# A change to a kernel

A Trainium2 kernel in raw Bass. Each change is traced through the code before it is run; then its result is given, and at the end why.

## The inputs

The reference program's inputs, by name, type and shape:

~~~text
x: float32 [4096, 256]
adj: int32 [4096, 4096]
L0_gnn_W_self: float32 [256, 256]
L0_gnn_b_self: float32 [256]
L0_gnn_W_nb: float32 [256, 256]
L0_gnn_b_nb: float32 [256]
L0_gnn_W_comb: float32 [512, 256]
L0_gnn_b_comb: float32 [256]
L0_ffn_Wg: float32 [256, 8]
L0_ffn_bg: float32 [8]
L0_ffn_W1: float32 [8, 256, 256]
L0_ffn_b1: float32 [8, 256]
L0_ffn_W2: float32 [8, 256, 256]
L0_ffn_b2: float32 [8, 256]
~~~

## The kernel

This version passes the check below. Parts that the changes do not touch are left out, as marked.

~~~python
from contextlib import ExitStack
import concourse.bass as bass
from concourse import mybir
ALU = mybir.AluOpType
ACT = mybir.ActivationFunctionType
AX = mybir.AxisListType
F32 = mybir.dt.float32
F16 = mybir.dt.float16
F8 = mybir.dt.float8e4
I32 = mybir.dt.int32
U32 = mybir.dt.uint32
RED = bass.bass_isa.ReduceOp
P = 128
Q = 32
G = P // Q
EPS = 1e-5
XS = 2.0 ** 11
def gnn_moe_kernel(nc, x, adj, W_self, b_self, W_nb, b_nb, W_comb, b_comb, Wg, bg, W1, b1, W2, b2, out):
    N, D = x.shape
    E, _, H = W1.shape
    NT = N // P
    B = 4
    NG = NT // B
    KT = D // P
    NQ = N // G
    TT = 2 * P
    CAP = N + TT
    ET = -(-((2 * N + E * (TT - 1)) // TT) // B) * B
    DUM = ET - 2 * N // TT
    RW = 2 * D + 2
    assert D == H == 2 * P and N % (G * P) == 0 and E == 8 and B == 4
    xs_dram = nc.dram_tensor("dispatched", (E * CAP + DUM * TT, RW), F16, kind="Internal").ap()
    yp_dram = nc.dram_tensor("pair_out", (2 * N + (E + DUM) * TT, D), F32, kind="Internal").ap()
    x_v = x.rearrange("(g k c e) d -> g k c (e d)", g=G, k=NG, c=Q, e=B)
    out_v = out.rearrange("(g k c e) d -> g k c (e d)", g=G, k=NG, c=Q, e=B)
    adj_v = adj.rearrange("(b k r e) (g j) -> k e g r b j", b=G, k=NG, r=Q, e=B, g=G)
    yp_v = yp_dram[0:2 * N, :].rearrange("(g k c e) d -> g k c (e d)", g=G, k=NG, c=Q, e=2 * B)
    with ExitStack() as ctx:
        def sb(name, shape, dt):
            return ctx.enter_context(nc.sbuf_tensor(name, shape, dt))
        def sem(name):
            return ctx.enter_context(nc.semaphore(name))
        bank = [ctx.enter_context(nc.psum_tensor(f"bank{i}", [P, 512], F32)) for i in range(8)]
# ... lines 44 to 52 left out
        rows = sb("rows", [P, NT * RW], F16)
        row16 = rows[:, :].rearrange("p (t d) -> p t d", t=NT)
        self_sb = rows[:, :].bitcast(F32).rearrange("p (t d) -> p t d", t=NT)
        z_flat = sb("z_flat", [P, NT * (D + 1)], F16)
        z_hi = z_flat[:, :].rearrange("p (t d) -> p t d", t=NT)
        z_lo = sb("z_lo", [P, NT, D], F16)
        stage = sb("stage", [P, 4, 2, NQ], I32)
        mask = sb("mask", [P, 2, G, NQ], F8)
        maskT = sb("maskT", [P, 4, G * NQ], F8)
        w12 = sb("w12", [P, E, 2, 2, KT, H], F16)
        wst = sb("wst", [P, 2, KT, H], F32)
        b1c = sb("b1c", [P, E, KT], F32)
# ... lines 65 to 75 left out
        iota8 = sb("iota8", [P, E], F32)
        region = sb("region", [P, E], F32)
        mhalf = sb("mhalf", [P, B], F32)
        pid = sb("pid", [P, NT, 2], I32)
        st6 = sb("st6", [P, 2, B, 6], F32)
        mv = sb("mv", [P, B, 2], F32)
        ve = sb("ve", [P, 2, NT], F32)
# ... lines 83 to 93 left out
        tidf = sb("tidf", [P, B, 2], F32)
        hot = sb("hot", [P, 2, B, E], F32)
        both = sb("both", [P, B, E], F16)
        base = sb("base", [P, B + 1, E], F16)
# ... lines 98 to 101 left out
        slot = sb("slot", [P, NT, 2], I32)
# ... lines 103 to 118 left out
        s12 = sb("s12", [P, 2], F32)
# ... lines 120 to 127 left out
        texp = sb("texp", [P, ET], F32)
        tjmp = sb("tjmp", [P, ET], F32)
        padf = sb("padf", [P, E], F32)
        tab = sb("tab", [P, 2, ET], I32)
        padrow = sb("padrow", [P, E], I32)
        enum = sb("enum", [P, 4, 2], I32)
        pad = sb("pad", [P, 2, 2 * D], F16)
        padn = sb("padn", [P, E + DUM, 2], I32)
        mask16 = mask[:, :, :, :].rearrange("p a b c -> p (a b c)").bitcast(F16)
        wf = mask16[:, 0:4 * KT * D].rearrange("p (q t n) -> p q t n", q=2, t=KT)
        hl = mask16[:, 4 * KT * D:4 * KT * D + 8 * D].rearrange("p (a n) -> p a n", a=4)
        b2_bc = z_flat[:, :].bitcast(F32)[:, 0:E * H].rearrange("p (e n) -> p e n", e=E)
        ring = stage[:, :, :, :].rearrange("p a b c -> p (a b c)").bitcast(F32)
        cuts = [0]
        def cut(n):
            cuts[0] += n
            assert cuts[0] <= 8 * NQ
            return ring[:, cuts[0] - n:cuts[0]]
# ... lines 146 to 149 left out
        cuts[0] = 0
        R = 4
        erow = cut(R * RW).bitcast(F16).rearrange("p (a s n) -> p a s n", a=R, s=2)
        ehid = cut(2 * TT * KT).rearrange("p (a t n) -> p a t n", a=2, t=KT)
        ehl = cut(2 * TT * KT).bitcast(F16).rearrange("p (a q t n) -> p a q t n", a=2, q=2, t=KT)
        exT = cut(2 * TT * KT).bitcast(F16).rearrange("p (a q n) -> p a (q n)", a=2, q=4)
        tio = cut(ET * E).rearrange("p (t e) -> p t e", t=ET)
# ... lines 157 to 160 left out
        ysb = self_sb[:, 0:2 * R, 0:D].rearrange("p (a s) n -> p a s n", s=2)
# ... lines 162 to 167 left out
        s_w, s_small, s_b12 = sem("weights_loaded"), sem("small_loaded"), sem("expert_biases_loaded")
        s_x = [sem("x0_loaded"), sem("x1_loaded"), sem("x2_loaded"), sem("x_rest_loaded")]
        s_iot, s_b2 = sem("table_iotas"), sem("b2_loaded")
        s_io, s_cst, s_idt, s_pad = sem("iotas"), sem("constants"), sem("identity"), sem("pad_rows")
# ... lines 172 to 181 left out
        s_xh2, s_hi2, s_lo2, s_tp2, s_xT2, s_lgp = (sem(n) for n in (
            "normalised2", "hi2", "lo2", "transposed2", "transposed2_copied", "logits_product"))
        s_lg = sem("logits")
        s_rc, s_both, s_sl, s_rkp, s_slot = (sem(n) for n in ("route_chain", "one_hots", "slot_chain", "ranks", "slots"))
        s_id, s_sc = sem("pair_numbers"), [sem("first_dispatched"), sem("second_dispatched")]
        s_ew, s_emx, s_emr, s_ech, s_es, s_et, s_eh, s_el = (sem(n) for n in (
            "expert_weights_loaded", "expert_max", "expert_max_all", "expert_chain", "expert_scales", "expert_scaled",
            "expert_hi", "expert_lo"))
        s_tot, s_tch, s_tab, s_padw, s_dum = (sem(n) for n in (
            "totals", "table_chain", "tables", "pads_written", "dummies_written"))
        s_wd, s_wx, s_wc, s_wm = sem("logit_gap"), sem("gap_exp"), sem("mix_chain"), sem("mix_weights")
        s_er = [sem(f"expert_rows_loaded{i}") for i in range(R)]
        s_etp, s_idc, s_exT, s_ehp, s_eg, s_ehi, s_elo, s_eyp, s_ey = (sem(n) for n in (
            "e_transposed", "e_numbers_copied", "e_transposed_copied", "e_hidden_product", "e_hidden", "e_hidden_hi", "e_hidden_lo",
            "e_out_product", "e_out"))
        s_ysc = [sem(f"outputs_scattered{i}") for i in range(R)]
        s_yl, s_o1, s_o2, s_out = [sem("pairs_loaded0"), sem("pairs_loaded1")], sem("first_added"), sem("second_added"), sem("out_written")
        class Chain:
            def __init__(self, eng, s, base):
                self.eng, self.s, self.base, self.n = eng, s, base, 0
            def __call__(self, ins):
                self.n += 1
                ins.then_inc(self.s, 1)
                self.eng.wait_ge(self.s, self.base + self.n)
        def flat(a, t):
            return a[:, at(t), :].rearrange("p o n -> p (o n)")
        def spread(a, n=B):
            return a[:, :].rearrange("p (o e) -> p o e", o=1).to_broadcast((P, n, E))
        def at(t, n=1):
            return slice(t, t + n) if isinstance(t, int) else bass.ds(t, n)
        def div(t, u, known, lag, n):
            return (known - lag) // n if known is not None else (B // n) * kreg[0] + (u - lag) // n
        kreg = [None]
        X1, NORM, LOGIT, SCORE, HOT, SLOT = 3, 4, 6, 9, 12, 15
        EMAX, ESCALE, ESPLIT = 4, 5, 6
        GATE_STEPS = NT + SLOT - B + 1
        def steps(eng, step, peel, end, total=None, tail=0):
            total = NT if total is None else total
            for t in range(B * peel):
                step(t, t, t)
            with eng.Fori(peel, total // B - tail) as k:
                kreg[0] = k
                for e in range(B):
                    step(B * k + e, e, None)
            for t in range(total - B * tail, end):
                step(t, t, t)
        def live(known, lag, total=None):
            total = NT if total is None else total
            return known is None or 0 <= known - lag < total
        def write_pads(eng, to, n, s):
            to = to.rearrange("(p s) n -> p s n", s=2)
            eng.dma_start(to[:, :, 0:2 * D], pad[:, :, :]).then_inc(s, 16)
            eng.dma_start(to[:, :, 2 * D:RW].bitcast(I32).rearrange("p s o -> p (s o)"), padn[:, n, :],
                          allow_slow_non_contiguous=True).then_inc(s, 16)
        def load_experts(eng, held, lags, t, u, known):
            kept = {j: r for j, r in held.get("tiles", {}).items() if u > 0}
            held["tiles"] = {}
            for lag in lags:
                if live(known, lag, ET):
                    held[lag] = kept.get(u - lag)
                    if held[lag] is None:
                        held[lag] = eng.value_load(tab[0:1, 1, at(t - lag)], min_val=0, max_val=E - 1)
                    kept[u - lag] = held[lag]
            held["tiles"] = {j: r for j, r in kept.items() if j > u - max(lags)}
        def apart(eng):
            eng.nop(nofuse=True)
        block = ctx.enter_context(nc.Block())
        @block.sync
        def _(sp):
            def load_x(k, s):
                for g in range(G):
                    sp.dma_start(x_sb[Q * g:Q * g + Q, B * k:B * k + B, :].rearrange("p e d -> p (e d)"),
                                 x_v[g, k]).then_inc(s, 16)
            load_x(0, s_x[0])
            for w, m in enumerate((W_self, W_nb)):
                sp.dma_start(wraw[:, w], m.rearrange("(t p) n -> p t n", p=P)).then_inc(s_w, 16)
            sp.dma_start(wraw[:, 2:4].rearrange("p w t n -> p (w t) n"),
                         W_comb.rearrange("(t p) n -> p t n", p=P)).then_inc(s_w, 16)
            for k in range(1, NG):
                load_x(k, s_x[min(k, 3)])
            def load_adj(t, u, known):
                for h in range(2):
                    s = 2 * (u % 2) + h
                    if known is None or known >= 2:
                        sp.wait_ge((s_mD, s_mA)[h], t - 1)
                    for g in range(G):
                        if known is not None:
                            src = adj_v[t // B, t % B, g]
                        else:
                            src = adj_v[bass.ds(kreg[0], 1), u, g].rearrange("o r b j -> (o r) b j")
                        sp.dma_start(stage[Q * g:Q * g + Q, s], src[:, 2 * h:2 * h + 2, :]).then_inc(s_adj[s], 16)
            sp.wait_ge(s_cp, 1)
            sp.wait_ge(s_wf, 2)
            steps(sp, load_adj, 1, NT)
            sp.wait_ge(s_pad, 2)
            sp.wait_ge(s_tab, 2)
            for e in range(E):
                row = sp.value_load(padrow[0:1, e:e + 1], min_val=0, max_val=E * CAP - TT)
                write_pads(sp, xs_dram[bass.ds(row, TT), :], e, s_padw)
            sp.wait_ge(s_padw, 32 * E)
            sp.wait_ge(s_dum, 32 * DUM)
            for c in range(2):
                sp.wait_ge(s_sc[c], 16 * NT)
            def load_rows(t, u, known):
                a = u % R
                if known is None or known >= R:
                    sp.wait_ge(s_etp, t - R + 1)
                    sp.wait_ge(s_idc, t - R + 1)
                    apart(sp)
                row = sp.value_load(tab[0:1, 0, at(t)], min_val=0, max_val=E * CAP + (DUM - 1) * TT)
                sp.dma_start(erow[:, a], xs_dram[bass.ds(row, TT), :].rearrange("(p s) n -> p s n", s=2)).then_inc(s_er[a], 16)
            steps(sp, load_rows, 1, ET, ET)
            for a in range(R):
                sp.wait_ge(s_ysc[a], 32 * (ET // R))
            def load_pairs(k, par, first):
                if not first:
                    sp.wait_ge(s_o2, B * (k - 1))
                    apart(sp)
                for g in range(G):
                    src = yp_v[g, k] if first else yp_v[g, at(k)].rearrange("o c n -> (o c) n")
                    sp.dma_start(yin[Q * g:Q * g + Q, par].rearrange("p e k n -> p (e k n)"), src).then_inc(s_yl[par], 16)
            for k in range(2):
                load_pairs(k, k, True)
            with sp.Fori(1, NG // 2) as kk:
                for par in range(2):
                    load_pairs(2 * kk + par, par, False)
            sp.wait_ge(s_out, 16 * G * NG)
        @block.gpsimd
        def _(pool):
# ... lines 311 to 316 left out
            gp.iota(diff[:, :], [[1, P]], base=0, channel_multiplier=-1).then_inc(s_io, 1)
            gp.memset(mhalf[:, :], -0.5).then_inc(s_io, 1)
            small = dict(channel_multiplier=0, allow_small_or_imprecise_dtypes=True)
            gp.iota(iota8[:, :], [[1, E]], base=0, **small).then_inc(s_io, 1)
            gp.iota(region[:, :], [[CAP, E]], base=0, **small).then_inc(s_io, 1)
            for g in range(G):
                pool.wait_ge(s_io, 4 + g)
                gp.iota(pid[Q * g:Q * g + Q, :, :], [[2 * P, NG], [2, B], [1, 2]], base=2 * NQ * g,
                        channel_multiplier=2 * B).then_inc(s_io, 1)
            pool.wait_ge(s_io, 8)
            gp.memset(pad[:, :, :], 0.0).then_inc(s_pad, 1)
            gp.iota(padn[:, :, :], [[TT, E + DUM], [1, 2]], base=2 * N, channel_multiplier=2).then_inc(s_pad, 1)
            def rstd(k):
                pool.wait_ge(s_ve, k + 1)
                gp.tensor_tensor(rs[:, 0, B * k:B * k + B], ve[:, 0, B * k:B * k + B], mhalf[:, :], ALU.pow).then_inc(s_rs, 1)
            rstd(0)
            pool.wait_ge(s_fmx, 2)
            gp.partition_all_reduce(fmr[:, :], fmx[:, :], P, RED.absmax).then_inc(s_fmr, 1)
            for k in range(1, NG):
                rstd(k)
            for e in range(E):
                pool.dma_start(b1c[:, e, :], b1[e].rearrange("(t p) -> p t", p=P), allow_slow_non_contiguous=True).then_inc(s_b12, 16)
            pool.wait_ge(s_pad, 2)
            for q in range(DUM):
                write_pads(pool, xs_dram[E * CAP + q * TT:E * CAP + (q + 1) * TT, :], E + q, s_dum)
            def expert_load(k):
                if k:
                    pool.wait_ge(s_el, 2 * k)
                for w, m in enumerate((W1, W2)):
                    pool.dma_start(wst[:, w], m[k].rearrange("(t p) n -> p t n", p=P)).then_inc(s_ew, 16)
            def expert_max(k):
                pool.wait_ge(s_emx, k + 1)
                gp.partition_all_reduce(emr[:, :], emx[:, :], P, RED.absmax).then_inc(s_emr, 1)
            def expert_scale(k):
                pool.wait_ge(s_es, k + 1)
                for w in range(2):
                    gp.tensor_scalar(wst[:, w], wst[:, w], s12[:, w:w + 1], None, ALU.mult).then_inc(s_et, 1)
            def expert_split(k):
                pool.wait_ge(s_et, 2 * k + 2)
                for w in range(2):
                    gp.tensor_copy(w12[:, k, w, 0], wst[:, w]).then_inc(s_eh, 1)
                pool.wait_ge(s_eh, 2 * k + 2)
                for w in range(2):
                    gp.tensor_tensor(w12[:, k, w, 1], wst[:, w], w12[:, k, w, 0], ALU.subtract).then_inc(s_el, 1)
            def numbers(k, c):
                gp.tensor_copy(self_sb[:, B * k:B * k + B, D:D + 1].bitcast(I32), pid[:, B * k:B * k + B, c:c + 1]).then_inc(s_id, 1)
            def dispatch(k, c):
                if c == 0:
                    pool.wait_ge(s_lo2, B * k + B)
                    pool.wait_ge(s_hi2, B * k + B)
                    pool.wait_ge(s_slot, k + 1)
                else:
                    pool.wait_ge(s_sc[0], 16 * B * (k + 1))
                numbers(k, c)
                pool.wait_ge(s_id, 2 * k + c + 1)
                for t in range(B * k, B * k + B):
                    gp.indirect_dma_start(
                        out=xs_dram[:, :], out_offset=bass.IndirectOffsetOnAxis(ap=slot[:, t, c:c + 1], axis=0),
                        in_=self_sb[:, t, :].bitcast(F16), in_offset=None).then_inc(s_sc[c], 16)
            expert_load(0)
            for s in range(GATE_STEPS + 1):
                if 0 <= s - X1 < NT:
                    t = s - X1
                    pool.wait_ge(s_ve2, t + 1)
                    gp.tensor_tensor(rs[:, 1, t:t + 1], ve[:, 1, t:t + 1], mhalf[:, 0:1], ALU.pow).then_inc(s_rs2, 1)
                for lag, part in ((EMAX, expert_max), (ESCALE, expert_scale), (ESPLIT, expert_split)):
                    if 0 <= s - lag < NT and (s - lag) % B == 0:
                        part((s - lag) // B)
                        if part is expert_split and s - lag + B < NT:
                            expert_load((s - lag) // B + 1)
                if s == NT + X1:
                    pool.wait_ge(s_mm, NT)
                    gp.iota(q256[:, :, :], [[0, E], [TT, N // TT]], base=0, **small).then_inc(s_iot, 1)
                    gp.iota(tio[:, :, :], [[1, ET], [0, E]], base=0, **small).then_inc(s_iot, 1)
                    pool.dma_start(b2_bc[:, :, :].rearrange("p e n -> p (e n)"),
                                   b2.rearrange("(o e) n -> o (e n)", o=1).to_broadcast((P, E * H))).then_inc(s_b2, 16)
                if s >= SLOT and s % B == SLOT % B:
                    dispatch((s - SLOT) // B, 0)
                if s > SLOT and s % B == (SLOT + 1) % B:
                    dispatch((s - SLOT) // B, 1)
            def scatter(t, u, known):
                if live(known, 3, ET):
                    a = (u - 3) % R
                    pool.wait_ge(s_idc, t - 2)
                    pool.wait_ge(s_ey, t - 2)
                    apart(pool)
                    for s in range(2):
                        gp.indirect_dma_start(
                            out=yp_dram[:, :], out_offset=bass.IndirectOffsetOnAxis(ap=enum[:, a, s:s + 1], axis=0),
                            in_=ysb[:, a, s, :], in_offset=None).then_inc(s_ysc[a], 16)
                if live(known, 0, ET):
                    a = u % R
                    if known is None or known >= R:
                        pool.wait_ge(s_ysc[a], 32 * div(t, u, known, 0, R))
                    pool.wait_ge(s_er[a], 16 * (div(t, u, known, 0, R) + 1))
                    apart(pool)
                    gp.tensor_copy(enum[:, a, :], erow[:, a, :, 2 * D:RW].bitcast(I32).rearrange("p s o -> p (s o)")).then_inc(s_idc, 1)
            steps(pool, scatter, 1, ET + 3, ET)
        @block.scalar
        def _(act):
            sc = nc.scalar
# ... lines 418 to 438 left out
            def main_step(t, u, known):
# ... lines 440 to 447 left out
                if live(known, NORM):
                    act.wait_ge(s_xh2, t - NORM + 1)
                    sc.copy(row16[:, at(t - NORM), 0:D].rearrange("p o d -> p (o d)"), xh[:, (u - NORM) % 2, :]).then_inc(s_hi2, 1)
                if live(known, LOGIT):
                    act.wait_ge(s_tp2, t - LOGIT + 1)
                    if known is None or known - LOGIT >= 4:
                        act.wait_ge(s_lgp, t - LOGIT - 3)
                    sc.copy(xT[:, (u - LOGIT) % 4, :], tps[(u - LOGIT) % 2][:, :]).then_inc(s_xT2, 1)
            act.wait_ge(s_cst, 1)
            act.wait_ge(s_zp, NT)
            steps(act, main_step, 3, NT + LOGIT)
            act.wait_ge(s_wd, 1)
            sc.activation(wexp[:, :], wdif[:, :], ACT.Exp).then_inc(s_wx, 1)
            def expert_step(t, u, known):
                ex = act.value_load(tab[0:1, 1, at(t)], min_val=0, max_val=E - 1)
                if known is None or known >= 2:
                    act.wait_ge(s_elo, t - 1)
                for h in range(KT):
                    act.wait_ge(s_ehp, 2 * t + h + 1)
                    sc.activation(ehid[:, u % 2, h, :], hps[2 * (u % 2) + h][:, 0:TT], ACT.Gelu,
                                  bias=b1c[:, bass.ds(ex, 1), h], scale=sc1[:, bass.ds(ex, 1)]).then_inc(s_eg, 1)
                act.wait_ge(s_eg, 2 * t + 2)
                if known is None or known >= 2:
                    act.wait_ge(s_eyp, t - 1)
                sc.activation(ehl[:, u % 2, 0].rearrange("p t n -> p (t n)"), ehid[:, u % 2].rearrange("p t n -> p (t n)"),
                              ACT.Copy, scale=shs[:, bass.ds(ex, 1)]).then_inc(s_ehi, 1)
            act.wait_ge(s_tab, 2)
            act.wait_ge(s_b12, 16 * E)
            steps(act, expert_step, 1, ET, ET)
            with act.Fori(0, NG) as k:
                act.wait_ge(s_o2, B * k + B)
                for g in range(G):
                    act.dma_start(out_v[g, bass.ds(k, 1)].rearrange("o c n -> (o c) n"),
                                  x_sb[Q * g:Q * g + Q, bass.ds(B * k, B), :].rearrange("p e d -> p (e d)")).then_inc(s_out, 16)
        @block.vector
        def _(dve):
            v = nc.vector
            def stats_a(k):
                for e in range(B):
                    v.bn_stats(st6[:, 0, e, :], flat(x_sb, B * k + e)).then_inc(s_st, 1)
                dve.wait_ge(s_st, 2 * B * k + B)
                for e in range(B):
                    if e == 0:
                        apart(dve)
                    v.bn_aggr(mv[:, e, :], st6[:, 0, e, :]).then_inc(s_st, 1)
                dve.wait_ge(s_st, 2 * B * (k + 1))
                v.tensor_scalar(ve[:, 0, at(B * k, B)], mv[:, :, 1],
                                EPS, XS ** -2, ALU.add, ALU.mult).then_inc(s_ve, 1)
            def stats_b(k):
                dve.wait_ge(s_rs, k + 1)
                v.scalar_tensor_tensor(nbx[:, at(B * k, B)], mv[:, :, 0],
                                       -1.0, rs[:, 0, at(B * k, B)], ALU.mult, ALU.mult).then_inc(s_nb, 1)
            def powers(ch, out_, inv, mx):
                ch(v.tensor_scalar(mx, mx, 1e-30, None, ALU.max))
                ch(v.tensor_scalar(out_.bitcast(U32), mx.bitcast(U32), 0x7F800000, None, ALU.bitwise_and))
                ch(v.reciprocal(inv, out_))
# ... lines 504 to 564 left out
            def main_step(t, u, known):
# ... lines 566 to 601 left out
                if live(known, X1):
# ... lines 603 to 608 left out
                    dve.wait_ge(s_s2, 2 * j + 2)
                    v.tensor_scalar(ve[:, 1, at(j)], mv2[:, r, 1:2], EPS, XS ** -2, ALU.add, ALU.mult).then_inc(s_ve2, 1)
                if u % B == EMAX % B and live(known, EMAX):
                    expert_max(div(t, u, known, EMAX, B))
                if u % B == ESCALE % B and live(known, ESCALE):
                    expert_scales(div(t, u, known, ESCALE, B))
                if live(known, SCORE):
                    i = t - SCORE
                    dve.wait_ge(s_lgp, i + 1)
                    v.scalar_tensor_tensor(lg[:, (u - SCORE) % B, :], lbank[(u - SCORE) % 2][:, 0:E], scw[:, 3:4], bg_bc[:, :],
                                           ALU.mult, ALU.add).then_inc(s_lg, 1)
                if u % B == HOT % B and live(known, HOT):
                    choose(div(t, u, known, HOT, B))
                if u % B == SLOT % B and live(known, SLOT):
                    slots(div(t, u, known, SLOT, B))
            def expert_max(k):
                dve.wait_ge(s_ew, 32 * (k + 1))
                dve.wait_ge(s_b12, 16 * E)
                for w in range(2):
                    v.tensor_reduce(emx[:, w:w + 1], wst[:, w].rearrange("p t n -> p (t n)"), AX.X, ALU.max, apply_absolute_value=True)
                v.tensor_reduce(emx[:, 2:3], flat(b1c, k), AX.X, ALU.max, apply_absolute_value=True).then_inc(s_emx, 1)
            def expert_scales(k):
                dve.wait_ge(s_emr, k + 1)
                ch = Chain(dve, s_ech, 4 * k)
                v.tensor_copy(ecl[:, 0:2], emr[:, 0:2])
                ch(v.scalar_tensor_tensor(ecl[:, 2:3], emr[:, 0:1], float(D), emr[:, 2:3], ALU.mult, ALU.add))
                powers(ch, ep2[:, :], ein[:, :], ecl[:, :])
                v.tensor_scalar(sc1[:, at(k)], ep2[:, 0:1], 2.0 ** -14 / XS, None, ALU.mult)
                v.tensor_scalar(shs[:, at(k)], ein[:, 2:3], 2.0 ** 14, None, ALU.mult)
                v.scalar_tensor_tensor(sc2[:, at(k)], ep2[:, 2:3], 2.0 ** -28, ep2[:, 1:2], ALU.mult, ALU.mult)
                v.tensor_scalar(s12[:, :], ein[:, 0:2], 2.0 ** 14, None, ALU.mult).then_inc(s_es, 1)
            def choose(k):
                dve.wait_ge(s_lg, B * (k + 1))
                if not isinstance(k, int) or k:
                    dve.wait_ge(s_both, k)
                ch = Chain(dve, s_rc, HN * k)
                apart(dve)
                for b_ in range(B):
                    last = v.max(top[:, b_, :], lg[:, b_, :])
                ch(last)
                v.tensor_copy(m12[:, at(B * k, B), :], top[:, :, 0:2])
                for b_ in range(B):
                    last = v.max_index(tidx[:, b_, :], top[:, b_, :], lg[:, b_, :])
                ch(last)
                ch(v.tensor_copy(tidf[:, :, :], tidx[:, :, 0:2]))
                for c in range(2):
                    last = v.tensor_tensor(hot[:, c], spread(iota8), tidf[:, :, c:c + 1].to_broadcast((P, B, E)), ALU.is_equal)
                ch(last)
                ch(v.tensor_tensor(both[:, :, :], hot[:, 0], hot[:, 1], ALU.add))
                ch(v.tensor_copy(base[:, 0, :], base[:, B, :]))
                for b_ in range(B - 1):
                    ch(v.tensor_tensor(base[:, b_ + 1, :], base[:, b_, :], both[:, b_, :], ALU.add))
                v.tensor_tensor(base[:, B, :], base[:, B - 1, :], both[:, B - 1, :], ALU.add).then_inc(s_both, 1)
                assert ch.n == HN
            HN = 6 + B - 1
            def slots(k):
                dve.wait_ge(s_rkp, k + 1)
                ch = Chain(dve, s_sl, 3 * k)
                ch(v.tensor_tensor(rk[:, :, :], rbank[:, 0:B * E].rearrange("p (b e) -> p b e", b=B), spread(region), ALU.add))
                for c in range(2):
                    last = v.tensor_tensor(pick[:, c], hot[:, c], rk[:, :, :], ALU.mult)
                ch(last)
                ch(v.tensor_reduce(slotf[:, :, :], pick[:, :, :, :], AX.X, ALU.add))
                v.tensor_copy(slot[:, at(B * k, B), :].rearrange("p t c -> p c t"), slotf[:, :, :]).then_inc(s_slot, 1)
# ... lines 673 to 694 left out
            def expert_step(t, u, known):
                load_experts(dve, expert_of, (1, 3), t, u, known)
                if live(known, 0, ET):
                    dve.wait_ge(s_etp, t + 1)
                    if known is None or known >= 2:
                        dve.wait_ge(s_ehp, 2 * t - 2)
                    v.tensor_copy(exT[:, u % 2, :], etp16[u % 2]).then_inc(s_exT, 1)
                if live(known, 3, ET):
                    j, a, ex = t - 3, (u - 3) % R, expert_of[3]
                    dve.wait_ge(s_eyp, j + 1)
                    if known is None or known - 3 >= R:
                        dve.wait_ge(s_ysc[a], 32 * div(t, u, known, 3, R))
                    v.scalar_tensor_tensor(ysb[:, a, :, :], fold[(u - 3) % 2][:, :].rearrange("p (s n) -> p s n", s=2),
                                           sc2[:, bass.ds(ex, 1)], b2_bc[:, bass.ds(ex, 1), :].to_broadcast((P, 2, H)),
                                           ALU.mult, ALU.add).then_inc(s_ey, 1)
                if live(known, 1, ET):
                    j, r, ex = t - 1, (u - 1) % 2, expert_of[1]
                    dve.wait_ge(s_ehi, j + 1)
                    v.scalar_tensor_tensor(ehl[:, r, 1].rearrange("p t n -> p (t n)"), ehid[:, r].rearrange("p t n -> p (t n)"),
                                           shs[:, bass.ds(ex, 1)], ehl[:, r, 0].rearrange("p t n -> p (t n)"),
                                           ALU.mult, ALU.subtract).then_inc(s_elo, 1)
            dve.wait_ge(s_b2, 16)
            steps(dve, expert_step, 2, ET + 3, ET)
            def combine(k, kk, par):
                dve.wait_ge(s_yl[par], 16 * G * (kk + 1))
                for e in range(B):
                    t = B * k + e
                    v.scalar_tensor_tensor(flat(x_sb, t), yin[:, par, e, 0, :], wts[:, 0, at(t)], flat(x_sb, t), ALU.mult, ALU.add).then_inc(s_o1, 1)
                for e in range(B):
                    t = B * k + e
                    dve.wait_ge(s_o1, B * (k + 1))
                    v.scalar_tensor_tensor(flat(x_sb, t), yin[:, par, e, 1, :], wts[:, 1, at(t)], flat(x_sb, t), ALU.mult, ALU.add).then_inc(s_o2, 1)
# ... lines 727 to 731 left out
        def _(pe):
            mm = nc.tensor.matmul
            PARTS = ((0, 0), (1, 0), (0, 1))
# ... lines 735 to 779 left out
            def neighbours(u, half):
                n = NT // 2
                for i in range(n * half, n * half + n):
                    a = maskT8[u % 4][:, i // B, :, i % B]
                    mm(acc[u % 2][:, 0:D + 1], a, z_hi[:, i, :], start=(i == 0), stop=False)
                    last = mm(acc[u % 2][:, 0:D], a, z_lo[:, i, :], start=False, stop=(i == NT - 1))
                return last
# ... lines 787 to 831 left out
            def expert_step(t, u, known):
                load_experts(pe, expert_of, (1, 2), t, u, known)
                if live(known, 0, ET):
                    a = u % R
                    pe.wait_ge(s_er[a], 16 * (div(t, u, known, 0, R) + 1))
                    if known is None or known >= 2:
                        pe.wait_ge(s_exT, t - 1)
                    for q in range(2 * KT):
                        for s in range(2):
                            last = nc.tensor.transpose(etp16[u % 2][:, q * TT + s * P:q * TT + s * P + P],
                                                       erow[:, a, s, q * P:q * P + P], ident[:, :])
                    last.then_inc(s_etp, 1)
                if live(known, 1, ET):
                    j, r = t - 1, (u - 1) % 2
                    pe.wait_ge(s_exT, j + 1)
                    if known is None or known - 1 >= 2:
                        pe.wait_ge(s_eg, 2 * j - 2)
                    ex = expert_of[1]
                    for h in range(KT):
                        n = 0
                        for xp, wp in PARTS:
                            for kt in range(KT):
                                w = w12[:, bass.ds(ex, 1), 0, wp, kt, h * P:h * P + P].rearrange("p o n -> p (o n)")
                                last = mm(hps[2 * r + h][:, 0:TT], w, exT[:, r, (xp * KT + kt) * TT:(xp * KT + kt + 1) * TT],
                                          start=(n == 0), stop=(n == 3 * KT - 1))
                                n += 1
                        last.then_inc(s_ehp, 1)
                if live(known, 2, ET):
                    j, r = t - 2, (u - 2) % 2
                    ex = expert_of[2]
                    pe.wait_ge(s_elo, j + 1)
                    if known is None or known - 2 >= 2:
                        pe.wait_ge(s_ey, j - 1)
                    for s in range(2):
                        n = 0
                        for xp, wp in PARTS:
                            for kt in range(KT):
                                w = w12[:, bass.ds(ex, 1), 1, wp, kt, :].rearrange("p o n -> p (o n)")
                                last = mm(fold[r][:, s * H:s * H + H], ehl[:, r, xp, kt, s * P:s * P + P], w,
                                          start=(n == 0), stop=(n == 3 * KT - 1))
                                n += 1
                    last.then_inc(s_eyp, 1)
# ... lines 874 to 876 left out
_INS = ['x', 'adj', 'L0_gnn_W_self', 'L0_gnn_b_self', 'L0_gnn_W_nb', 'L0_gnn_b_nb', 'L0_gnn_W_comb', 'L0_gnn_b_comb',
        'L0_ffn_Wg', 'L0_ffn_bg', 'L0_ffn_W1', 'L0_ffn_b1', 'L0_ffn_W2', 'L0_ffn_b2']
def kernel(**inputs):
# ... lines 880 to 885 left out
    for name in _INS:
        a = _np.ascontiguousarray(inputs[name])
        arrays[f"in_{name}_dram"] = a
        args.append(nc.dram_tensor(f"in_{name}_dram", a.shape, _mybir.dt.from_np(a.dtype), kind="ExternalInput").ap())
    args.append(nc.dram_tensor("out_0_dram", inputs['x'].shape, _mybir.dt.float32, kind="ExternalOutput").ap())
# ... lines 891 to 894 left out
~~~

## The check

Each version is built for the chip and then run in the instruction-level simulator with its race detector on. The run must end, and the outputs must be finite and agree with the reference within bounds. A version can fail by a data race, a semaphore race, a deadlock, NaN or inf, wrong values, a read of memory that it has not written, or a refusal by the build. The simulator fills memory that was never written with NaN and refuses most reads of bytes that still belong to an earlier tile.

## Change 1, to the kernel above

~~~diff
--- before.py
+++ after.py
@@ -27,10 +27,10 @@
     CAP = N + TT
     ET = -(-((2 * N + E * (TT - 1)) // TT) // B) * B
     DUM = ET - 2 * N // TT
-    RW = 2 * D + 2
+    RW = 2 * D + 4
     assert D == H == 2 * P and N % (G * P) == 0 and E == 8 and B == 4
     xs_dram = nc.dram_tensor("dispatched", (E * CAP + DUM * TT, RW), F16, kind="Internal").ap()
-    yp_dram = nc.dram_tensor("pair_out", (2 * N + (E + DUM) * TT, D), F32, kind="Internal").ap()
+    yp_dram = nc.dram_tensor("pair_out", (2 * N, D), F32, kind="Internal").ap()
     x_v = x.rearrange("(g k c e) d -> g k c (e d)", g=G, k=NG, c=Q, e=B)
     out_v = out.rearrange("(g k c e) d -> g k c (e d)", g=G, k=NG, c=Q, e=B)
     adj_v = adj.rearrange("(b k r e) (g j) -> k e g r b j", b=G, k=NG, r=Q, e=B, g=G)
@@ -53,6 +53,7 @@
         rows = sb("rows", [P, NT * RW], F16)
         row16 = rows[:, :].rearrange("p (t d) -> p t d", t=NT)
         self_sb = rows[:, :].bitcast(F32).rearrange("p (t d) -> p t d", t=NT)
+        row32 = rows[:, :].bitcast(I32).rearrange("p (t d) -> p t d", t=NT)
         z_flat = sb("z_flat", [P, NT * (D + 1)], F16)
         z_hi = z_flat[:, :].rearrange("p (t d) -> p t d", t=NT)
         z_lo = sb("z_lo", [P, NT, D], F16)
@@ -76,7 +77,6 @@
         iota8 = sb("iota8", [P, E], F32)
         region = sb("region", [P, E], F32)
         mhalf = sb("mhalf", [P, B], F32)
-        pid = sb("pid", [P, NT, 2], I32)
         st6 = sb("st6", [P, 2, B, 6], F32)
         mv = sb("mv", [P, B, 2], F32)
         ve = sb("ve", [P, 2, NT], F32)
@@ -131,8 +131,8 @@
         tab = sb("tab", [P, 2, ET], I32)
         padrow = sb("padrow", [P, E], I32)
         enum = sb("enum", [P, 4, 2], I32)
-        pad = sb("pad", [P, 2, 2 * D], F16)
-        padn = sb("padn", [P, E + DUM, 2], I32)
+        pad = sb("pad", [P, 2, RW], F16)
+        pad32 = pad[:, :, :].rearrange("p s n -> p (s n)").bitcast(I32).rearrange("p (s n) -> p s n", s=2)
         mask16 = mask[:, :, :, :].rearrange("p a b c -> p (a b c)").bitcast(F16)
         wf = mask16[:, 0:4 * KT * D].rearrange("p (q t n) -> p q t n", q=2, t=KT)
         hl = mask16[:, 4 * KT * D:4 * KT * D + 8 * D].rearrange("p (a n) -> p a n", a=4)
@@ -150,6 +150,7 @@
         cuts[0] = 0
         R = 4
         erow = cut(R * RW).bitcast(F16).rearrange("p (a s n) -> p a s n", a=R, s=2)
+        erow32 = ring[:, 0:R * RW].bitcast(I32).rearrange("p (a s n) -> p a s n", a=R, s=2)
         ehid = cut(2 * TT * KT).rearrange("p (a t n) -> p a t n", a=2, t=KT)
         ehl = cut(2 * TT * KT).bitcast(F16).rearrange("p (a q t n) -> p a q t n", a=2, q=2, t=KT)
         exT = cut(2 * TT * KT).bitcast(F16).rearrange("p (a q n) -> p a (q n)", a=2, q=4)
@@ -183,9 +184,9 @@
             "normalised2", "hi2", "lo2", "transposed2", "transposed2_copied", "logits_product"))
         s_lg = sem("logits")
         s_rc, s_both, s_sl, s_rkp, s_slot = (sem(n) for n in ("route_chain", "one_hots", "slot_chain", "ranks", "slots"))
-        s_id, s_sc = sem("pair_numbers"), [sem("first_dispatched"), sem("second_dispatched")]
-        s_ew, s_emx, s_emr, s_ech, s_es, s_et, s_eh, s_el = (sem(n) for n in (
-            "expert_weights_loaded", "expert_max", "expert_max_all", "expert_chain", "expert_scales", "expert_scaled",
+        s_sc = sem("dispatched")
+        s_ew, s_emx, s_emr, s_ech, s_es, s_eh, s_el = (sem(n) for n in (
+            "expert_weights_loaded", "expert_max", "expert_max_all", "expert_chain", "expert_scales",
             "expert_hi", "expert_lo"))
         s_tot, s_tch, s_tab, s_padw, s_dum = (sem(n) for n in (
             "totals", "table_chain", "tables", "pads_written", "dummies_written"))
@@ -213,7 +214,7 @@
             return (known - lag) // n if known is not None else (B // n) * kreg[0] + (u - lag) // n
         kreg = [None]
         X1, NORM, LOGIT, SCORE, HOT, SLOT = 3, 4, 6, 9, 12, 15
-        EMAX, ESCALE, ESPLIT = 4, 5, 6
+        EMAX, ESCALE, ESPLIT = 1, 2, 3
         GATE_STEPS = NT + SLOT - B + 1
         def steps(eng, step, peel, end, total=None, tail=0):
             total = NT if total is None else total
@@ -228,11 +229,13 @@
         def live(known, lag, total=None):
             total = NT if total is None else total
             return known is None or 0 <= known - lag < total
-        def write_pads(eng, to, n, s):
-            to = to.rearrange("(p s) n -> p s n", s=2)
-            eng.dma_start(to[:, :, 0:2 * D], pad[:, :, :]).then_inc(s, 16)
-            eng.dma_start(to[:, :, 2 * D:RW].bitcast(I32).rearrange("p s o -> p (s o)"), padn[:, n, :],
-                          allow_slow_non_contiguous=True).then_inc(s, 16)
+        def write_pads(eng, experts):
+            eng.wait_ge(s_pad, 2)
+            eng.wait_ge(s_tab, 2)
+            for e in experts:
+                row = eng.value_load(padrow[0:1, e:e + 1], min_val=0, max_val=E * CAP - TT)
+                eng.dma_start(xs_dram[bass.ds(row, TT), :].rearrange("(p s) n -> p (s n)", s=2),
+                              pad[:, :, :].rearrange("p s n -> p (s n)")).then_inc(s_padw, 16)
         def load_experts(eng, held, lags, t, u, known):
             kept = {j: r for j, r in held.get("tiles", {}).items() if u > 0}
             held["tiles"] = {}
@@ -273,15 +276,10 @@
             sp.wait_ge(s_cp, 1)
             sp.wait_ge(s_wf, 2)
             steps(sp, load_adj, 1, NT)
-            sp.wait_ge(s_pad, 2)
-            sp.wait_ge(s_tab, 2)
-            for e in range(E):
-                row = sp.value_load(padrow[0:1, e:e + 1], min_val=0, max_val=E * CAP - TT)
-                write_pads(sp, xs_dram[bass.ds(row, TT), :], e, s_padw)
-            sp.wait_ge(s_padw, 32 * E)
-            sp.wait_ge(s_dum, 32 * DUM)
-            for c in range(2):
-                sp.wait_ge(s_sc[c], 16 * NT)
+            write_pads(sp, range(0, E, 2))
+            sp.wait_ge(s_padw, 16 * E)
+            sp.wait_ge(s_dum, 16 * DUM)
+            sp.wait_ge(s_sc, 16 * 2 * NT)
             def load_rows(t, u, known):
                 a = u % R
                 if known is None or known >= R:
@@ -321,11 +319,12 @@
             gp.iota(region[:, :], [[CAP, E]], base=0, **small).then_inc(s_io, 1)
             for g in range(G):
                 pool.wait_ge(s_io, 4 + g)
-                gp.iota(pid[Q * g:Q * g + Q, :, :], [[2 * P, NG], [2, B], [1, 2]], base=2 * NQ * g,
+                gp.iota(row32[Q * g:Q * g + Q, :, D:D + 1], [[2 * P, NG], [2, B], [0, 1]], base=2 * NQ * g,
                         channel_multiplier=2 * B).then_inc(s_io, 1)
             pool.wait_ge(s_io, 8)
             gp.memset(pad[:, :, :], 0.0).then_inc(s_pad, 1)
-            gp.iota(padn[:, :, :], [[TT, E + DUM], [1, 2]], base=2 * N, channel_multiplier=2).then_inc(s_pad, 1)
+            pool.wait_ge(s_pad, 1)
+            gp.iota(pad32[:, :, D:D + 1], [[1, 2], [0, 1]], base=2 * N, channel_multiplier=2).then_inc(s_pad, 1)
             def rstd(k):
                 pool.wait_ge(s_ve, k + 1)
                 gp.tensor_tensor(rs[:, 0, B * k:B * k + B], ve[:, 0, B * k:B * k + B], mhalf[:, :], ALU.pow).then_inc(s_rs, 1)
@@ -334,11 +333,11 @@
             gp.partition_all_reduce(fmr[:, :], fmx[:, :], P, RED.absmax).then_inc(s_fmr, 1)
             for k in range(1, NG):
                 rstd(k)
-            for e in range(E):
-                pool.dma_start(b1c[:, e, :], b1[e].rearrange("(t p) -> p t", p=P), allow_slow_non_contiguous=True).then_inc(s_b12, 16)
+            pool.dma_start(b1c[:, :, :], b1.rearrange("e (t p) -> p e t", p=P), allow_slow_non_contiguous=True).then_inc(s_b12, 16)
             pool.wait_ge(s_pad, 2)
             for q in range(DUM):
-                write_pads(pool, xs_dram[E * CAP + q * TT:E * CAP + (q + 1) * TT, :], E + q, s_dum)
+                pool.dma_start(xs_dram[E * CAP + q * TT:E * CAP + (q + 1) * TT, :].rearrange("(p s) n -> p (s n)", s=2),
+                               pad[:, :, :].rearrange("p s n -> p (s n)")).then_inc(s_dum, 16)
             def expert_load(k):
                 if k:
                     pool.wait_ge(s_el, 2 * k)
@@ -347,43 +346,25 @@
             def expert_max(k):
                 pool.wait_ge(s_emx, k + 1)
                 gp.partition_all_reduce(emr[:, :], emx[:, :], P, RED.absmax).then_inc(s_emr, 1)
-            def expert_scale(k):
-                pool.wait_ge(s_es, k + 1)
-                for w in range(2):
-                    gp.tensor_scalar(wst[:, w], wst[:, w], s12[:, w:w + 1], None, ALU.mult).then_inc(s_et, 1)
-            def expert_split(k):
-                pool.wait_ge(s_et, 2 * k + 2)
-                for w in range(2):
-                    gp.tensor_copy(w12[:, k, w, 0], wst[:, w]).then_inc(s_eh, 1)
-                pool.wait_ge(s_eh, 2 * k + 2)
-                for w in range(2):
-                    gp.tensor_tensor(w12[:, k, w, 1], wst[:, w], w12[:, k, w, 0], ALU.subtract).then_inc(s_el, 1)
-            def numbers(k, c):
-                gp.tensor_copy(self_sb[:, B * k:B * k + B, D:D + 1].bitcast(I32), pid[:, B * k:B * k + B, c:c + 1]).then_inc(s_id, 1)
-            def dispatch(k, c):
-                if c == 0:
-                    pool.wait_ge(s_lo2, B * k + B)
-                    pool.wait_ge(s_hi2, B * k + B)
-                    pool.wait_ge(s_slot, k + 1)
-                else:
-                    pool.wait_ge(s_sc[0], 16 * B * (k + 1))
-                numbers(k, c)
-                pool.wait_ge(s_id, 2 * k + c + 1)
+            def dispatch(k):
+                pool.wait_ge(s_lo2, B * k + B)
+                pool.wait_ge(s_hi2, B * k + B)
+                pool.wait_ge(s_slot, k + 1)
                 for t in range(B * k, B * k + B):
-                    gp.indirect_dma_start(
-                        out=xs_dram[:, :], out_offset=bass.IndirectOffsetOnAxis(ap=slot[:, t, c:c + 1], axis=0),
-                        in_=self_sb[:, t, :].bitcast(F16), in_offset=None).then_inc(s_sc[c], 16)
+                    for c in range(2):
+                        gp.indirect_dma_start(
+                            out=xs_dram[:, :], out_offset=bass.IndirectOffsetOnAxis(ap=slot[:, t, c:c + 1], axis=0),
+                            in_=self_sb[:, t, :].bitcast(F16), in_offset=None).then_inc(s_sc, 16)
             expert_load(0)
-            for s in range(GATE_STEPS + 1):
+            for s in range(GATE_STEPS):
                 if 0 <= s - X1 < NT:
                     t = s - X1
                     pool.wait_ge(s_ve2, t + 1)
                     gp.tensor_tensor(rs[:, 1, t:t + 1], ve[:, 1, t:t + 1], mhalf[:, 0:1], ALU.pow).then_inc(s_rs2, 1)
-                for lag, part in ((EMAX, expert_max), (ESCALE, expert_scale), (ESPLIT, expert_split)):
-                    if 0 <= s - lag < NT and (s - lag) % B == 0:
-                        part((s - lag) // B)
-                        if part is expert_split and s - lag + B < NT:
-                            expert_load((s - lag) // B + 1)
+                if 0 <= s - EMAX < NT and (s - EMAX) % B == 0:
+                    expert_max((s - EMAX) // B)
+                if 0 <= s - ESPLIT - 1 < NT - B and (s - ESPLIT - 1) % B == 0:
+                    expert_load((s - ESPLIT - 1) // B + 1)
                 if s == NT + X1:
                     pool.wait_ge(s_mm, NT)
                     gp.iota(q256[:, :, :], [[0, E], [TT, N // TT]], base=0, **small).then_inc(s_iot, 1)
@@ -391,27 +372,17 @@
                     pool.dma_start(b2_bc[:, :, :].rearrange("p e n -> p (e n)"),
                                    b2.rearrange("(o e) n -> o (e n)", o=1).to_broadcast((P, E * H))).then_inc(s_b2, 16)
                 if s >= SLOT and s % B == SLOT % B:
-                    dispatch((s - SLOT) // B, 0)
-                if s > SLOT and s % B == (SLOT + 1) % B:
-                    dispatch((s - SLOT) // B, 1)
+                    dispatch((s - SLOT) // B)
             def scatter(t, u, known):
-                if live(known, 3, ET):
-                    a = (u - 3) % R
-                    pool.wait_ge(s_idc, t - 2)
-                    pool.wait_ge(s_ey, t - 2)
-                    apart(pool)
-                    for s in range(2):
-                        gp.indirect_dma_start(
-                            out=yp_dram[:, :], out_offset=bass.IndirectOffsetOnAxis(ap=enum[:, a, s:s + 1], axis=0),
-                            in_=ysb[:, a, s, :], in_offset=None).then_inc(s_ysc[a], 16)
-                if live(known, 0, ET):
-                    a = u % R
-                    if known is None or known >= R:
-                        pool.wait_ge(s_ysc[a], 32 * div(t, u, known, 0, R))
-                    pool.wait_ge(s_er[a], 16 * (div(t, u, known, 0, R) + 1))
-                    apart(pool)
-                    gp.tensor_copy(enum[:, a, :], erow[:, a, :, 2 * D:RW].bitcast(I32).rearrange("p s o -> p (s o)")).then_inc(s_idc, 1)
-            steps(pool, scatter, 1, ET + 3, ET)
+                a = u % R
+                pool.wait_ge(s_idc, t + 1)
+                pool.wait_ge(s_ey, t + 1)
+                apart(pool)
+                for s in range(2):
+                    gp.indirect_dma_start(
+                        out=yp_dram[:, :], out_offset=bass.IndirectOffsetOnAxis(ap=enum[:, a, s:s + 1], axis=0),
+                        in_=ysb[:, a, s, :], in_offset=None, bounds_check=2 * N - 1, oob_is_err=False).then_inc(s_ysc[a], 16)
+            steps(pool, scatter, 1, ET, ET)
         @block.scalar
         def _(act):
             sc = nc.scalar
@@ -453,9 +424,17 @@
                     if known is None or known - LOGIT >= 4:
                         act.wait_ge(s_lgp, t - LOGIT - 3)
                     sc.copy(xT[:, (u - LOGIT) % 4, :], tps[(u - LOGIT) % 2][:, :]).then_inc(s_xT2, 1)
+                if u % B == ESPLIT % B and live(known, ESPLIT):
+                    expert_hi(div(t, u, known, ESPLIT, B))
+            def expert_hi(k):
+                act.wait_ge(s_es, k + 1)
+                for w in range(2):
+                    sc.activation(w12[:, at(k), w, 0].rearrange("p o t n -> p (o t n)"), wst[:, w].rearrange("p t n -> p (t n)"),
+                                  ACT.Copy, scale=s12[:, w:w + 1]).then_inc(s_eh, 1)
             act.wait_ge(s_cst, 1)
             act.wait_ge(s_zp, NT)
             steps(act, main_step, 3, NT + LOGIT)
+            write_pads(act, range(1, E, 2))
             act.wait_ge(s_wd, 1)
             sc.activation(wexp[:, :], wdif[:, :], ACT.Exp).then_inc(s_wx, 1)
             def expert_step(t, u, known):
@@ -612,6 +591,8 @@
                     expert_max(div(t, u, known, EMAX, B))
                 if u % B == ESCALE % B and live(known, ESCALE):
                     expert_scales(div(t, u, known, ESCALE, B))
+                if u % B == ESPLIT % B and live(known, ESPLIT):
+                    expert_lo(div(t, u, known, ESPLIT, B))
                 if live(known, SCORE):
                     i = t - SCORE
                     dve.wait_ge(s_lgp, i + 1)
@@ -637,6 +618,13 @@
                 v.tensor_scalar(shs[:, at(k)], ein[:, 2:3], 2.0 ** 14, None, ALU.mult)
                 v.scalar_tensor_tensor(sc2[:, at(k)], ep2[:, 2:3], 2.0 ** -28, ep2[:, 1:2], ALU.mult, ALU.mult)
                 v.tensor_scalar(s12[:, :], ein[:, 0:2], 2.0 ** 14, None, ALU.mult).then_inc(s_es, 1)
+            def expert_lo(k):
+                dve.wait_ge(s_eh, 2 * k + 2)
+                for w in range(2):
+                    v.scalar_tensor_tensor(w12[:, at(k), w, 1].rearrange("p o t n -> p (o t n)"),
+                                           wst[:, w].rearrange("p t n -> p (t n)"), s12[:, w:w + 1],
+                                           w12[:, at(k), w, 0].rearrange("p o t n -> p (o t n)"),
+                                           ALU.mult, ALU.subtract).then_inc(s_el, 1)
             def choose(k):
                 dve.wait_ge(s_lg, B * (k + 1))
                 if not isinstance(k, int) or k:
@@ -651,6 +639,7 @@
                     last = v.max_index(tidx[:, b_, :], top[:, b_, :], lg[:, b_, :])
                 ch(last)
                 ch(v.tensor_copy(tidf[:, :, :], tidx[:, :, 0:2]))
+                v.tensor_copy(row32[:, at(B * k, B), D + 1:D + 2], tidf[:, :, 0:1])
                 for c in range(2):
                     last = v.tensor_tensor(hot[:, c], spread(iota8), tidf[:, :, c:c + 1].to_broadcast((P, B, E)), ALU.is_equal)
                 ch(last)
@@ -713,6 +702,11 @@
                     v.scalar_tensor_tensor(ehl[:, r, 1].rearrange("p t n -> p (t n)"), ehid[:, r].rearrange("p t n -> p (t n)"),
                                            shs[:, bass.ds(ex, 1)], ehl[:, r, 0].rearrange("p t n -> p (t n)"),
                                            ALU.mult, ALU.subtract).then_inc(s_elo, 1)
+                    a = (u - 1) % R
+                    if known is None or known - 1 >= R:
+                        dve.wait_ge(s_ysc[a], 32 * div(t, u, known, 1, R))
+                    v.scalar_tensor_tensor(enum[:, a, :], erow32[:, a, :, D + 1], texp[:, at(j)], erow32[:, a, :, D],
+                                           ALU.not_equal, ALU.add).then_inc(s_idc, 1)
             dve.wait_ge(s_b2, 16)
             steps(dve, expert_step, 2, ET + 3, ET)
             def combine(k, kk, par):
~~~

### Trace

1. The hunks in order.
 - Sizes: `RW` becomes 2D+4; `yp_dram` shrinks to 2N rows.
 - `row32`, an I32 view of `rows`, is added; `pid` goes.
 - `pad` takes full rows, `pad32` views it; `padn` goes.
 - `erow32` views the start of `ring`.
 - `s_sc` becomes one semaphore; `s_id` and `s_et` go. EMAX, ESCALE, ESPLIT become 1, 2, 3.
 - `write_pads` is rewritten, one DMA per expert, shared by SP and ACT on `s_padw`; SP's waits are rescaled.
 - Pool: iotas into `row32` and `pad32`; one DMA for `b1c` on `s_b12`; one DMA per dummy tile on `s_dum`; scale/split parts removed; `dispatch` merged; `scatter` loses its copy and gains a bounds check.
 - ACT: `expert_hi`, `write_pads(act, ...)`.
 - DVE: `expert_lo`, a copy into `row32`, and `enum` computed in `expert_step`.

2. Sizes. The Pool gate loop handles E = 8 experts at one per B = 4 steps over NT, so NT = 32, N = 4096, NQ = 1024. With D = 256, RW = 516, so a row is 258 words: 256 of data, word 256 the number, word 257 the expert. `rows` grows by 32·2·2 = 128 bytes and `pad` by 16; `pid` (256) and `padn` (128) go. Net space falls. The visible expert ring cuts are 4·516 + 3·1024 + 40·8 = 5456 words of 8192. `erow32 = ring[:, 0:R * RW]` covers exactly the first cut, 2064 words, viewed as 4·2·258. The views agree.

3. Pair numbers. `gp.iota(row32[Q * g:Q * g + Q, :, D:D + 1], [[2 * P, NG], [2, B], [0, 1]], base=2 * NQ * g, channel_multiplier=2 * B)` yields 2·(NQ·g + 128k + 4c + e), twice the token number under `x_v`. For g = 1, k = 0, c = 1, e = 2 it is 2048 + 8 + 4 = 2060, token 1030. Count per partition is 8·4 = 32, matching the 32 columns. The waits 4+g and then 8 still count four earlier and four new increments, and `pool.wait_ge(s_io, 8)` precedes every dispatch.

4. Are pad rows initialised before use? The memset increments `s_pad` to 1, the added `pool.wait_ge(s_pad, 1)` orders the iota, which brings it to 2, and both pad writers wait for 2. Pad numbers run from 2N = 8192 to 8447; plus 0 or 1 all exceed `bounds_check=2 * N - 1`, so with `oob_is_err=False` the scatter is meant to drop them.

5. Pad semaphores. SP writes experts 0, 2, 4, 6, ACT 1, 3, 5, 7: eight DMAs at 16 give 128 = `16 * E`. Dummies: ET = 40, DUM = 8, eight DMAs give 128 = `16 * DUM`. Dispatch: 2·32 DMAs at 16 give 1024 = `16 * 2 * NT`. All three are waits for the full total, so no partial count can satisfy them early.

6. The `b1c` load. Before: `for e in range(E): pool.dma_start(b1c[:, e, :], ...).then_inc(s_b12, 16)`, eight DMAs, total 128. After: `pool.dma_start(b1c[:, :, :], b1.rearrange("e (t p) -> p e t", p=P), ...).then_inc(s_b12, 16)`, one DMA, total 16. Shapes agree: [128, 8, 2] on both sides.
 Which lines wait on it? DVE `expert_max` has `dve.wait_ge(s_b12, 16 * E)`, ACT has `act.wait_ge(s_b12, 16 * E)`. Neither line is in any hunk: the DVE hunks around it start at the `ESCALE` call and at `shs`, the ACT hunk ends at `expert_step`. So both still ask for 128.
 Could another increment supply the missing 112? The only printed increment of `s_b12` is this one. In the passing version the eight DMAs summed to exactly the 128 that guards the whole of `b1c`; the name is `expert_biases_loaded`. Could a single DMA deliver more? The load's own `then_inc(s_b12, 16)` asks for 16, and the Trainium skill's DMA page says that for a DMA issued from GpSimd all 16 engines post a +1, so the single load ends at 16.

7. When is the wait met? DVE runs `steps` over `main_step`. At t = 1, `u % B == EMAX % B` is 1 == 1 and `live(1, 1)` is true, so `expert_max(div(1, 1, 1, 1, 4))` runs with k = 0. `dve.wait_ge(s_ew, 32)` passes: `expert_load(0)` issues two DMAs, 32 in all, and with k = 0 has no wait of its own. Then `s_b12 >= 128` with a value of 16. DVE stops there for ever, unless an earlier wait already held it.
 Consequence: `s_emx` stays 0, so Pool at s = 1, `(s - EMAX) % B == 0`, halts in `expert_max(0)` on `pool.wait_ge(s_emx, 1)`. No dispatch is reached. SP's table wait `s_tab` cannot be met, and ACT's `expert_hi` at t = 3 waits on `s_es`, which DVE increments only after `expert_max`.

8. Remaining places, briefly. Does splitting the weights read `s12` in time? ACT waits `s_es` k+1, then writes the high half from `wst`; DVE waits `s_eh` 2k+2 and writes the low half, incrementing `s_el` twice; Pool reloads `wst` after `s_el` 2k. The order is DVE → ACT → DVE → Pool, closed on both sides.
 `row32[:, ..., D + 1:D + 2]` is written by DVE after the chained `tidf` copy and before `s_slot` of the same group, which Pool awaits; later chain instructions on the FIFO engine follow it.
 `enum` is written after `s_ehi` j+1, which follows the tile's transposes and hence its row load; reuse is held by `s_ysc[a]` at 32·((j)//4), for j = 4 a value of 32, two scatters. Its operands are I32, an F32 `[P, 1]` scalar and I32, and numbers up to 8448 are below 2^24, so exact in the fp32 ALU.
 ACT now waits `s_tab` before `s_wd`; whether the table lines come before the `s_wx` wait lies in lines 673 to 694, left out. It is not needed for the finding.

9. Weighing. No printed line before the stall shows an unordered access or an illegal operand: the early new accesses are Pool's iotas, `pad` memset, `b1c` load and dummy writes, taken up in steps 3 to 6. The `s_b12` shortfall holds on every schedule, at DVE's second main step, and stops Pool, then the rest. The forecast is a hang, with DVE waiting for 128 on a semaphore that ends at 16.

Verdict before the run: it deadlocks (chance of passing: 3 in 100).

### Result

The version deadlocked.

~~~text
DeadlockException: Deadlock detected!
simulate(): machine quiescent with 15 timeline(s) still parked — deadlock:
  The program has branches, so an instruction said to be still to come may never run.
  Core 0: DVE is stuck at I-2334 (TensorReduce, kernel.py:609): expert_biases_loaded (Sem102) is 16 and must be >= 128. Everything found on this core that adds to it has run; PL I-645 (DMACopy, kernel.py:336) is the last in program order.
  Core 0: ACT is stuck at I-1309 (Activation, kernel.py:432): expert_scales (Sem169) is 
~~~

## Trying a fix

Step 6 found this fault: the single `b1c` load leaves `expert_biases_loaded` (Sem102) at 16, while DVE's `expert_max`, the TensorReduce in the message, needs 128. The same stale total stands in ACT's `act.wait_ge(s_b12, 16 * E)`, so both waits have to become 16.

~~~diff
--- before.py
+++ after.py
@@ -452,5 +452,5 @@
                               ACT.Copy, scale=shs[:, bass.ds(ex, 1)]).then_inc(s_ehi, 1)
             act.wait_ge(s_tab, 2)
-            act.wait_ge(s_b12, 16 * E)
+            act.wait_ge(s_b12, 16)
             steps(act, expert_step, 1, ET, ET)
             with act.Fori(0, NG) as k:
@@ -605,5 +605,5 @@
             def expert_max(k):
                 dve.wait_ge(s_ew, 32 * (k + 1))
-                dve.wait_ge(s_b12, 16 * E)
+                dve.wait_ge(s_b12, 16)
                 for w in range(2):
                     v.tensor_reduce(emx[:, w:w + 1], wst[:, w].rearrange("p t n -> p (t n)"), AX.X, ALU.max, apply_absolute_value=True)
~~~

One DMA fills all of `b1c` and brings `s_b12` to 16, so both waits are now met exactly when the whole load has landed. The patch takes no space and adds no access. What remains is what the stall hid, among it the weight split, the early `s_tab` wait on ACT, `enum` on DVE and the bounded scatter. The printed counts agree there, but left-out lines could still hold a second fault. Chance of passing: 77 in 100.

The patched version passed the check.

The run shows that both new waits can be met, and it shows no further fault behind the stall in the simulator; the patched version was not run on a chip. The patch cures the fault and keeps the single `b1c` load, giving up nothing and adding no wait. The two hunks were not tested apart. No other printed line waits on `s_b12`. The order of the table lines and the `s_wx` wait stays in left-out lines.

## Why change 1 failed

A wait for at least a count can be met only if the increments that reach the semaphore add up to it. The code gives both sides of that sum. Before the change, eight loads matched both waits. The new threshold is also sound for the data: the Trainium skill's DMA page says that the full 16 means all the data has landed. A chip would hang on the old waits as well, since the debugging page lists unsatisfiable semaphore waits as a cause of hangs; not run there.

The trace in hindsight. The forecast was right, and steps 6 and 7 decided it; their finding holds. One detail of step 6 is wrong: the first of the two DVE hunks it names starts at the call `expert_max(div(t, u, known, EMAX, B))`, one line above the `ESCALE` test. The wait on `s_b12` is still in no hunk. The parked ACT instruction fits step 7's chain, while Pool's place is not in the text shown. NT = 32 in step 2 is inferred from the loop, and DVE's starting steps in step 7 rest partly on left-out lines. Step 8's open doubt is settled for the simulator: the patched version passes with `write_pads(act, ...)` ahead of the `s_wd` wait.

To carry over. When several DMAs on one semaphore are merged into one, recompute the total of its increments and compare it with every wait on that semaphore, on every engine, including waits outside the diff.
